# A change to a kernel

A Trainium2 kernel in Tile. Each change is traced through the code before it is run; then its result is given, and at the end why.

## The inputs

The reference program's inputs, by name, type and shape:

~~~text
x: float32 [16, 1024, 128]
adj: float32 [16, 1024, 1024]
L0_gnn_W: float32 [128, 256]
L0_gnn_b: float32 [128]
L1_gnn_W: float32 [128, 128]
L1_gnn_b: float32 [128]
L2_gnn_We1: float32 [2, 256, 128]
L2_gnn_be1: float32 [2, 128]
L2_gnn_We2: float32 [2, 128, 1]
L2_gnn_be2: float32 [2, 1]
L2_gnn_Wu1: float32 [2, 256, 256]
L2_gnn_bu1: float32 [2, 256]
L2_gnn_Wu2: float32 [2, 256, 128]
L2_gnn_bu2: float32 [2, 128]
L2_gnn_gamma: float32 [2, 128]
L2_gnn_beta: float32 [2, 128]
L3_gnn_W: float32 [128, 128]
L3_gnn_a: float32 [256, 1]
~~~

## The kernel

This version passes the check below. Parts that the changes do not touch are left out, as marked.

~~~python
from contextlib import ExitStack
from itertools import chain, islice
import concourse.bass as bass
import concourse.tile as tile
from concourse import mybir
from concourse.masks import make_identity
from concourse._compat import with_exitstack
F32 = mybir.dt.float32
F16 = mybir.dt.float16
FP8 = mybir.dt.float8e4
I32 = mybir.dt.int32
AF = mybir.ActivationFunctionType
OP = mybir.AluOpType
AX = mybir.AxisListType
LN_EPS = 1e-5
L1_SLOPE = 0.01
L3_ALPHA = 0.2
L3_NEG = -1.0e12
C_OFF = 320
C_DIAG = 480
S_SCALE = 256.0
SUM_MAX = 1.0e30
LN_MAX = 11.5
LANES = ("m", "a", "c")
N_SCRATCH = {"m": 5, "a": 4, "c": 5}
N_ROW = {"m": 2, "a": 2, "c": 1}
N_HID = 6
MORE_OFF = 4
MORE_DIAG = 0
MAIN_US = 243.0
FIRST_US = 118.0
LAST_US = 75.0
SPLIT = (0, 1, 0, 0, 1, 0, 1, 0)
# ... lines 34 to 56 left out
):
    nc = tc.nc
    B, N, D = x.shape
    P = 128
    T = N // P
    HALF = 512
    NH = N // HALF
    L = we1.shape[0]
    KB = wu1.shape[2] // P
    G = 32
    J = P // G
    Q = T // NH
    CK_OFF = (C_OFF + P - 1) // P
    CK_DIAG = (C_DIAG + P - 1) // P
    TAIL = C_OFF % P
    assert 2 * TAIL == P
    assert D == P and N % HALF == 0
    const = ctx.enter_context(tc.tile_pool(name="const", bufs=1))
    ident = const.tile([P, P], F32, name="ident")
    make_identity(nc, ident)
    w01_sb = const.tile([P, 3, D], F32, name="w01_sb")
    nc.sync.dma_start(w01_sb[:, :2], w0.rearrange("o (h d) -> o h d", h=2))
    nc.sync.dma_start(w01_sb[:, 2], w1)
    b0_bc = const.tile([P, D], F32, name="b0_bc")
    nc.scalar.dma_start(b0_bc, b0[None, :].broadcast_to([P, D]))
    we1_sb = const.tile([P, L, 2, D], F32, name="we1_sb")
    we2_sb = const.tile([P, L], F32, name="we2_sb")
    we2_rows = const.tile([P, L, D], F32, name="we2_rows")
    be1_sb = const.tile([P, L], F32, name="be1_sb")
    scale_sb = const.tile([P, L, 2], F32, name="scale_sb")
# ... lines 87 to 94 left out
    b1_bc = const.tile([P, D], F32, name="b1_bc")
    nc.scalar.dma_start(b1_bc, b1[None, :].broadcast_to([P, D]))
    be2_bc = const.tile([P, L], F32, name="be2_bc")
    nc.scalar.dma_start(be2_bc, be2.rearrange("l o -> o l").broadcast_to([P, L]))
    wu1_sb = const.tile([P, L, 2, KB * P], F32, name="wu1_sb")
    wu2_sb = const.tile([P, L, KB, D], F32, name="wu2_sb")
# ... lines 101 to 103 left out
    bu1_sb = const.tile([P, L, KB], F32, name="bu1_sb")
    bu2_sb = const.tile([P, L], F32, name="bu2_sb")
# ... lines 106 to 110 left out
    for name, v in (("gamma", gamma), ("beta", beta)):
        rows[name] = const.tile([P, L, D], F32, name=f"{name}_bc")
        for l in range(L):
            nc.scalar.dma_start(rows[name][:, l], v[l : l + 1, :].broadcast_to([P, D]))
    w3_sb = const.tile([P, D], F32, name="w3_sb")
    nc.scalar.dma_start(w3_sb, w3)
    a3_sb = const.tile([P, 2], F32, name="a3_sb")
    nc.scalar.dma_start(a3_sb, a3.rearrange("(h d) o -> d (h o)", h=2))
    half_neg = const.tile([P, T], F32, name="half_neg")
    nc.vector.memset(half_neg, -0.5)
    v3 = const.tile([P, 2], F32, name="v3")
    v3_bc = const.tile([P, P], F32, name="v3_bc")
    slide = const.tile([P, L, 2 * G - 1], F32, name="slide")
    nc.vector.memset(slide, 0.0)
    wT = w01_sb
    with tc.tile_pool(name="w_ps", bufs=1, space=bass.MemoryType.PSUM) as w_ps:
        wT_ps = w_ps.tile([P, 3, P], F32, name="wT_ps")
# ... lines 128 to 130 left out
    def fold_weights():
        signs = slide[:, :, G - 1]
        nc.scalar.activation(signs, we2_sb, AF.Sign)
        nc.vector.tensor_mul(we2_sb, we2_sb, signs)
        nc.vector.tensor_mul(be1_sb, be1_sb, we2_sb)
        nc.scalar.activation(we2_rows, we2_rows, AF.Abs)
        for l in range(L):
            nc.vector.tensor_mul(
                we1_sb[:, l], we1_sb[:, l], we2_rows[:, l, None, :].to_broadcast([P, 2, D])
            )
    unit = const.tile([P, 2, L], F32, name="unit")
    def spread_v3(i):
        nc.vector.tensor_copy(v3_bc, v3[:, i : i + 1].to_broadcast([P, P]))
    def scale_layer(i):
        for l in range(L):
            for v in (we1_sb[:, l], be1_sb[:, l : l + 1]):
                nc.vector.tensor_scalar(v, v, unit[:, i, l : l + 1], None, op0=OP.mult)
    def flat(t):
        return t.rearrange("p t d -> p (t d)")
    def over_t(v, n=T):
        return v[:, None, :].to_broadcast([P, n, D])
    class Layers:
        def __init__(self, work, lane, n_scratch, psum, banks):
            self.work, self.lane = work, lane
            self.homes, self.home = [(f"h{lane}", n_scratch)], 0
            self.psum, self.banks, self.turn_of = psum, banks, 0
        def scratch(self, name):
            tag, bufs = self.homes[self.home % len(self.homes)]
            self.home += 1
            more = T if tag == "hc" else 0
            tile = self.work.tile([P, T * P + more], F32, tag=tag, name=name, bufs=bufs)
            return tile[:, : T * P].rearrange("p (t d) -> p t d", d=P)
        def wide(self, name):
            tile = self.work.tile(
                [P, T * (P + 1)], F32, tag=f"h{self.lane}", name=name, bufs=dict(self.homes)[f"h{self.lane}"]
            )
            return tile.rearrange("p (t d) -> p t d", d=P + 1)
        def small(self, shape, tag, name):
            return self.work.tile(shape, F32, tag=f"{tag}{self.lane}", name=name)
        def one(self, name):
            tag, bufs = self.banks[self.turn_of % len(self.banks)]
            self.turn_of += 1
            return self.psum.tile([P, HALF], F32, tag=tag, name=name, bufs=bufs)
        def halves(self, name):
            for h in range(NH):
                ps = self.one(f"{name}_{h}").rearrange("p (t d) -> p t d", d=P)
                yield range(h * Q, (h + 1) * Q), ps
        def spread(self, src, name):
# ... lines 179 to 189 left out
            nc.vector.tensor_add(st[:, 1], st[:, 1], st[:, 2])
            nc.vector.tensor_scalar(st[:, 1], st[:, 1], 1.0 / D, LN_EPS, op0=OP.mult, op1=OP.add)
            nc.gpsimd.tensor_tensor(st[:, 2], st[:, 1], half_neg[:, :n], op=OP.pow)
            nc.vector.tensor_scalar(st[:, 0], st[:, 0], 0.5, None, op0=OP.mult)
            return st[:, 2], st[:, 0], st[:, 3]
        def normal(self, src, dst, func, name):
            rstd, mean, less = self.spread(src, name)
            nc.vector.scalar_tensor_tensor(less, mean, -1.0, rstd, op0=OP.mult, op1=OP.mult)
            for t in range(T):
                nc.scalar.activation(
                    dst[:, t], src[:, t], func, scale=rstd[:, t : t + 1], bias=less[:, t : t + 1]
                )
        def transposed(self, src, name, dst=None):
            dst = self.scratch(f"hT_{name}") if dst is None else dst
            for ts, ps in self.halves(f"tp_{name}"):
                for i, t in enumerate(ts):
                    nc.tensor.transpose(ps[:, i], src[:, t], ident)
                nc.scalar.activation(dst[:, ts[0] : ts[-1] + 1], ps, AF.Copy)
            return dst
        def pre_ln(self, xt, name, dst=None, dstT=None):
            h = self.scratch(f"h_{name}") if dst is None else dst
            self.normal(xt, h, AF.Relu, name)
            return self.transposed(h, name, dstT)
        def by_node(self, hT, w, name):
            for ts, ps in self.halves(f"bn_{name}"):
                for i, t in enumerate(ts):
                    nc.tensor.matmul(ps[:, i], hT[:, t], w, start=True, stop=True)
                yield slice(ts[0], ts[-1] + 1), ps
        def by_feature(self, hT, w, dst, name):
            for ts, ps in self.halves(f"bf_{name}"):
                sl = slice(ts[0], ts[-1] + 1)
                nc.tensor.matmul(ps, w, hT[:, sl], start=True, stop=True)
                nc.scalar.activation(dst[:, sl], ps, AF.Copy)
        def neighbours(self, mat, z, name):
            ps = self.one(f"nb_{name}")[:, :D]
            for k in range(T):
                nc.tensor.matmul(ps, mat[:, k], z[:, k], start=(k == 0), stop=(k == T - 1))
            return ps
        def both(self, hT, w, name):
            for t in range(0, hT.shape[1], 2):
                ps = self.one(f"bb_{name}_{t}").rearrange("p (t v d) -> p t v d", v=2, d=D)
                for i in range(2):
                    nc.tensor.matmul(
                        ps[:, i].rearrange("p v d -> p (v d)"), hT[:, t + i],
                        w.rearrange("p v d -> p (v d)"), start=True, stop=True,
                    )
                yield slice(t, t + 2), ps
        def layer0_own(self, xt, name):
            hT = self.pre_ln(xt, f"0_{name}")
            z = self.scratch(f"z0_{name}")
            own = self.scratch(f"own_{name}")
            for sl, ps in self.both(hT, wT[:, 0:2], f"0_{name}"):
                nc.scalar.activation(z[:, sl], ps[:, :, 1], AF.Copy)
                nc.vector.tensor_add(own[:, sl], ps[:, :, 0], over_t(b0_bc, 2))
            return z, own
        def layer0_tile(self, t, mat, z, own, rdeg, name):
            ps = self.neighbours(mat, z, f"0_{name}_{t}")
            nc.vector.scalar_tensor_tensor(
                own[:, t], ps, rdeg[:, t : t + 1], own[:, t], op0=OP.mult, op1=OP.add
            )
        def layer0_end(self, xt, own):
            nc.vector.scalar_tensor_tensor(xt, own, 0.0, xt, op0=OP.max, op1=OP.add)
        def layer1(self, xt, strip, rdeg, name):
            hT = self.pre_ln(xt, f"1_{name}")
            yield 6
            z = self.scratch(f"z1_{name}")
            for sl, ps in self.by_node(hT, wT[:, 2], f"z1_{name}"):
                nc.scalar.activation(z[:, sl], ps, AF.Copy)
            o = self.scratch(f"o1_{name}")
            for t in range(T):
                ps = self.neighbours(strip(t), z, f"1_{name}_{t}")
                nc.vector.scalar_tensor_tensor(
                    o[:, t], ps, rdeg[:, t : t + 1], b1_bc, op0=OP.mult, op1=OP.add
                )
                yield 2
            nc.vector.scalar_tensor_tensor(o, o, L1_SLOPE, o, op0=OP.mult, op1=OP.max)
            nc.vector.tensor_add(xt, xt, o)
        def update(self, l, xf, xfT, msgT, dst, name):
            h2 = flat(self.scratch(f"h2s_{name}")).rearrange("p (k n) -> p k n", k=KB)
            for kb in range(KB):
                ps = self.one(f"h2_{name}_{kb}")
                for i, src in enumerate((xfT, msgT)):
                    nc.tensor.matmul(
                        ps, wu1_sb[:, l, i, kb * P : (kb + 1) * P], src,
                        start=(i == 0), stop=(i == 1),
                    )
                nc.scalar.activation(h2[:, kb], ps, AF.Relu, bias=bu1_sb[:, l, kb : kb + 1])
                yield 2
            new = self.scratch(f"xn_{name}")[:, :Q]
            ps = self.one(f"xn_{name}")
            for kb in range(KB):
                nc.tensor.matmul(
                    ps, wu2_sb[:, l, kb], h2[:, kb], start=(kb == 0), stop=(kb == KB - 1)
                )
            nc.scalar.activation(flat(new), ps, AF.Identity, bias=bu2_sb[:, l : l + 1])
            yield 2
            ps = self.one(f"tx_{name}").rearrange("p (t d) -> p t d", d=P)
            for t in range(Q):
                nc.tensor.transpose(ps[:, t], new[:, t], ident)
            nc.vector.tensor_add(dst, ps, xf)
            yield 1
            rstd, mean, _ = self.spread(dst, f"y_{name}")
            for t in range(Q):
                nc.vector.tensor_scalar(
                    dst[:, t], dst[:, t], mean[:, t : t + 1], rstd[:, t : t + 1],
                    op0=OP.subtract, op1=OP.mult,
                )
            yield 2
            nc.vector.tensor_mul(dst, dst, over_t(rows["gamma"][:, l], Q))
            nc.vector.tensor_add(dst, dst, over_t(rows["beta"][:, l], Q))
            yield 1
        def score_terms(self, hT, i, name):
            ps = self.one(f"whc_ps_{name}")
            for t in range(T):
                nc.tensor.matmul(ps[:, t : t + 1], hT[:, t], v3[:, i : i + 1], start=True, stop=True)
            col = self.small([P, T], "wh1", f"whc_{name}")
            nc.vector.tensor_copy(col, ps[:, :T])
            row = self.scratch(f"whr_{name}")
            self.by_feature(hT, v3_bc, row, f"whr_{name}")
            return col, flat(row)
        def layer3(self, xt, row, name):
            hT = self.pre_ln(xt, f"3_{name}")
            yield 6
            wh = self.scratch(f"wh_{name}")
            for sl, ps in self.by_node(hT, w3_sb, f"wh_{name}"):
                nc.scalar.activation(wh[:, sl], ps, AF.Copy)
            wh1, wh2 = self.score_terms(hT, 0, name)
            yield 8
            o = self.scratch(f"o3_{name}")
            rsum = self.small([P, 2, T], "rsum", f"rsum_{name}")
            for t in range(T):
                at = row(t)
                own = at[:, t * P : (t + 1) * P]
                nc.vector.tensor_add(own, own, ident)
                e = flat(self.scratch(f"e_{name}_{t}"))
                nc.vector.scalar_tensor_tensor(
                    e, wh2, wh1[:, t : t + 1], at, op0=OP.add, op1=OP.mult
                )
                nc.vector.tensor_scalar(at, at, 0.0, L3_NEG, op0=OP.is_le, op1=OP.mult)
                nc.vector.scalar_tensor_tensor(e, e, L3_ALPHA, e, op0=OP.mult, op1=OP.max)
                nc.vector.tensor_add(e, e, at)
                nmax = self.small([P, 1], "nmax", f"nmax_{name}_{t}")
                nc.vector.tensor_reduce(nmax, e, axis=AX.X, op=OP.max, negate=True)
                nc.scalar.activation(e, e, AF.Exp, bias=nmax, accum_out=rsum[:, 0, t : t + 1])
                attT = self.scratch(f"attT_{name}_{t}")
                for ks, ps in self.halves(f"attT_ps_{name}_{t}"):
                    for i, k in enumerate(ks):
                        nc.tensor.transpose(ps[:, i], e[:, k * P : (k + 1) * P], ident)
                    nc.scalar.activation(attT[:, ks[0] : ks[-1] + 1], ps, AF.Copy)
                hp = self.neighbours(attT, wh, f"3_{name}_{t}")
                nc.vector.reciprocal(rsum[:, 1, t : t + 1], rsum[:, 0, t : t + 1])
                nc.scalar.activation(o[:, t], hp, AF.Copy, scale=rsum[:, 1, t : t + 1])
                yield 5
            self.layer3_end(xt, o, name)
        def layer3_end(self, xt, o, name):
            neg = self.scratch(f"neg_{name}")
            nc.vector.tensor_scalar(neg, o, 0.0, None, op0=OP.min)
            nc.scalar.activation(neg, neg, AF.Exp)
            nc.vector.scalar_tensor_tensor(o, o, 0.0, neg, op0=OP.max, op1=OP.add)
            nc.vector.scalar_tensor_tensor(xt, o, -1.0, xt, op0=OP.add, op1=OP.add)
    OFF = [(t, s) for t in range(T) for s in range(t + 1, T)]
    BUCKETS = OFF + [(s, s) for s in range(T)]
    INDEX = {ts: i for i, ts in enumerate(BUCKETS)}
    RUNS = (
# ... lines 354 to 357 left out
    GROUPS = [tuple((t, s) for s, lo, hi in g for t in range(lo, hi)) for g in RUNS]
    DIAG = [tuple((s, s) for s in range(h * Q, (h + 1) * Q)) for h in range(NH)]
    GROUPS = [DIAG[0], *GROUPS, DIAG[1]]
    SECOND = min(k for k, g in enumerate(GROUPS) if any(max(tu) >= Q for tu in g))
    FIRST = max(k for k, g in enumerate(GROUPS) if any(min(tu) < Q for tu in g))
    assert sorted(sum(GROUPS, ())) == sorted(BUCKETS)
    def slots(t, s):
        return (C_DIAG, CK_DIAG) if t == s else (C_OFF, CK_OFF)
    class Batch:
        builds = iter(())
    L3_ROWS = ((0, 3), (3, 6), (6, 8))
    class Lane(Layers):
        fine = None
        def layer3(self, xt, strip, zero, name):
            hT = self.pre_ln(xt, f"3_{name}")
            yield 6
            wh = self.wide(f"wh_{name}")
            nc.vector.memset(wh[:, :, D : D + 1], 1.0)
            for sl, ps in self.by_node(hT, w3_sb, f"wh_{name}"):
                nc.scalar.activation(wh[:, sl, :D], ps, AF.Copy)
            wh2, wh1 = self.score_terms(hT, 1, name)
            yield 6
            o = self.scratch(f"o3_{name}")
            rsum = self.small([P, 2, T], "rsum", f"rsum_{name}")
            for lo, hi in L3_ROWS:
                n = hi - lo
                sums = self.one(f"hp_{name}_{lo}")[:, : n * (D + 1)]
                zero(sums)
                sums = sums.rearrange("p (t d) -> p t d", d=D + 1)
                for k in range(0, T, 2):
                    at = strip(k, lo, hi)
                    e = flat(self.scratch(f"e_{name}_{lo}_{k}"))[:, : 2 * n * P]
                    e = e.rearrange("p (k n) -> p k n", k=2)
                    for i in range(2):
                        if lo <= k + i < hi:
                            own = at[:, i, (k + i - lo) * P : (k + i + 1 - lo) * P]
                            nc.vector.tensor_add(own, own, ident)
                        nc.vector.scalar_tensor_tensor(
                            e[:, i], wh1[:, lo * P : hi * P], wh2[:, k + i : k + i + 1], at[:, i],
                            op0=OP.add, op1=OP.mult,
                        )
                    nc.vector.scalar_tensor_tensor(e, e, L3_ALPHA, e, op0=OP.mult, op1=OP.max)
                    nc.scalar.activation(e, e, AF.Exp)
                    nc.vector.scalar_tensor_tensor(e, at, 0.0, e, op0=OP.is_gt, op1=OP.mult)
                    for i in range(2):
                        for t in range(n):
                            nc.tensor.matmul(
                                sums[:, t], e[:, i, t * P : (t + 1) * P], wh[:, k + i, : D + 1],
                                start=False, stop=True, skip_group_check=True,
                            )
                    yield 1.2 * n
                nc.vector.tensor_copy(rsum[:, 0, lo:hi], sums[:, :, D])
                nc.vector.reciprocal(rsum[:, 1, lo:hi], rsum[:, 0, lo:hi])
                for t in range(n):
                    nc.scalar.activation(
                        o[:, lo + t], sums[:, t, :D], AF.Copy, scale=rsum[:, 1, lo + t : lo + t + 1]
                    )
            self.sums_seen(rsum, name)
            self.layer3_end(xt, o, name)
        def sums_seen(self, rsum, name):
            seen = self.small([P, T], "seen", f"seen_{name}")
            nc.vector.tensor_tensor(seen, rsum[:, 0], rsum[:, 1], op=OP.max)
            nc.vector.tensor_scalar(seen, seen, SUM_MAX, None, op0=OP.is_le)
            one = self.small([P, 1], "seen1", f"seen1_{name}")
            nc.vector.tensor_reduce(one, seen, axis=AX.X, op=OP.min)
            nc.vector.tensor_tensor(self.fine, self.fine, one, op=OP.min)
    class Edges:
        def __init__(self, stack):
            self.work = stack.enter_context(tc.tile_pool(name="work", bufs=2))
            self.con = stack.enter_context(tc.tile_pool(name="con", bufs=1))
            self.hot = stack.enter_context(tc.tile_pool(name="hot", bufs=1))
            self.dram = stack.enter_context(
                tc.tile_pool(name="dram", bufs=2, space=bass.MemoryType.DRAM)
            )
            self.psum = stack.enter_context(
                tc.tile_pool(name="psum", bufs=1, space=bass.MemoryType.PSUM)
            )
            own = {"m": ("pre", 2), "a": ("a", 1), "c": ("c", 1)}
            self.m, self.a, self.c = (
                Lane(self.work, v, N_SCRATCH[v], self.psum, [own[v]]) for v in LANES
            )
            self.up = [
                Lane(self.work, "m", N_SCRATCH["m"], self.psum, [(f"acc{h}", 1)]) for h in range(NH)
            ]
            self.own, self.rows_of, self.n_rows = own, {}, 0
            self.constants()
        def bank(self, tag, name):
            return self.psum.tile([P, HALF], F32, tag=tag, name=name)
        def acc(self, h, name):
            ps = self.psum.tile([P, HALF], F32, tag=f"acc{h}", name=name)
            self.zero(ps)
            return ps
        def zero(self, ps):
            nc.tensor.matmul(ps, self.zero16, self.iota2[:, : ps.shape[1]], start=True, stop=True)
        def constants(self):
            con = self.con
            self.eye16 = con.tile([P, P], F16, name="eye16")
            nc.vector.tensor_copy(self.eye16, ident)
            self.zero16 = con.tile([P, P], F16, name="zero16")
            nc.vector.memset(self.zero16, 0.0)
            self.ones16 = con.tile([P, 1], F16, name="ones16")
            nc.vector.memset(self.ones16, 1.0)
            self.iota2 = con.tile([P, HALF], F16, name="iota2")
            self.tri2 = con.tile([P, P], F16, name="tri2")
            self.low2 = con.tile([P, P], F16, name="low2")
            odd = con.tile([P, CK_DIAG], F32, name="odd")
            i0 = self.a.scratch("i0").bitcast(I32)[:, :Q]
            nc.gpsimd.iota(i0, pattern=[[2, HALF]], base=0, channel_multiplier=0)
            nc.vector.tensor_copy(self.iota2, i0)
            i1 = self.a.scratch("i1").bitcast(I32)[:, 0]
            nc.gpsimd.iota(i1, pattern=[[1, P]], base=0, channel_multiplier=-1)
            nc.vector.tensor_scalar(self.low2, i1, 0.0, 2.0, op0=OP.is_gt, op1=OP.mult)
            nc.vector.tensor_add(self.tri2, self.low2, ident)
            i2 = self.a.scratch("i2").bitcast(I32)[:, 0, :CK_DIAG]
            nc.gpsimd.iota(i2, pattern=[[2 * P, CK_DIAG]], base=1, channel_multiplier=2)
            nc.vector.tensor_copy(odd, i2)
            iota_off = con.tile([P, CK_OFF * P], F16, name="iota_off")
            nc.vector.tensor_copy(iota_off[:, :C_OFF], self.iota2[:, :C_OFF])
            nc.vector.tensor_copy(iota_off[:, C_OFF:], self.iota2[:, C_OFF - TAIL : C_OFF])
            odd_off = con.tile([P, CK_OFF], F32, name="odd_off")
            nc.vector.tensor_copy(odd_off, odd[:, :CK_OFF])
            last = odd_off[TAIL:, CK_OFF - 1 : CK_OFF]
            nc.vector.tensor_scalar(last, last, -2.0 * TAIL, None, op0=OP.add)
            self.iota = {True: self.iota2, False: iota_off}
            self.odd = {True: odd, False: odd_off}
            self.c.fine = con.tile([P, 1], F32, name="fine")
            nc.vector.memset(self.c.fine, 1.0)
            self.srow = con.tile([P, CK_DIAG * P], F32, name="srow")
            nc.vector.memset(self.srow, 0.0)
            self.most = con.tile([P, 2], F32, name="most")
            nc.vector.memset(self.most, 0.0)
        def scaled(self):
# ... lines 490 to 500 left out
            self.slide = con.tile([P, L, 2 * G - 1], F16, name="slide16")
            nc.vector.tensor_copy(self.slide, slide)
            self.be2 = con.tile([P, L], F32, name="be2_s")
            nc.vector.tensor_scalar(self.be2, be2_bc, 0.5, None, op0=OP.mult)
            self.down = con.tile([P, L], F32, name="down")
            nc.vector.tensor_scalar(self.down, unit[:, 1], 0.5, None, op0=OP.mult)
        def scale_terms(self):
# ... lines 508 to 510 left out
            lim = work.tile([P, L], F32, tag="deg", name="lim_x")
            nc.vector.memset(lim, LN_MAX)
            for l in range(1, L):
                nc.vector.scalar_tensor_tensor(
                    lim[:, l : l + 1], top[:, l - 1, 0:1], LN_MAX, top[:, l - 1, 1:2],
                    op0=OP.mult, op1=OP.add,
                )
            mag = self.a.scratch("mag")[:, : 2 * L].rearrange("p (l h) d -> p l h d", h=2)
# ... lines 519 to 526 left out
            bnd = work.tile([P, L], F32, tag="end", name="bnd")
            nc.vector.tensor_reduce(
                bnd, ps[:, : 2 * L].rearrange("p (l h) -> p l h", h=2), axis=AX.X, op=OP.add
            )
            nc.scalar.activation(lim, be1_sb, AF.Abs)
# ... lines 532 to 534 left out
            exp = work.tile([L, 4], F32, tag="cnt", name="exp")
            bits = exp.bitcast(I32)
            nc.vector.tensor_reduce(exp[:, 0:1], ps[:L, :P], axis=AX.X, op=OP.max)
            nc.vector.tensor_single_scalar(bits[:, 1:2], bits[:, 0:1], 23, op=OP.logical_shift_right)
            nc.vector.tensor_scalar(bits[:, 1:2], bits[:, 1:2], -1.0, 268.0, op0=OP.mult, op1=OP.add)
            nc.vector.tensor_scalar(bits[:, 1:2], bits[:, 1:2], 187.0, 67.0, op0=OP.min, op1=OP.max)
            nc.vector.tensor_scalar(bits[:, 2:3], bits[:, 1:2], -1.0, 254.0, op0=OP.mult, op1=OP.add)
            nc.vector.tensor_single_scalar(bits[:, 1:3], bits[:, 1:3], 23, op=OP.logical_shift_left)
            sel = work.tile([L, 2, L], F32, tag="wid", name="sel")
# ... lines 544 to 547 left out
            ones = work.tile([L, P], F32, tag="rank", name="ones")
# ... lines 549 to 555 left out
            self.be1 = self.con.tile([P, L, D], F32, name="be1_rows")
# ... lines 557 to 562 left out
        def load(self, lane, src, name):
            r = self.row(lane, name)
            nc.sync.dma_start(r, src)
            return r
        def row(self, lane, name):
            homes = self.rows_of.get(lane, lane)
            v = homes[self.n_rows % len(homes)]
            self.n_rows += 1
            return self.work.tile([P, T, P], F32, tag=f"row{v}", name=name, bufs=N_ROW[v])
        def alone(self, lane, others):
            v = lane.lane
            lane.banks = [self.own[w] for w in others or v]
            lane.homes = [(f"h{w}", N_SCRATCH[w]) for w in others or v]
            self.rows_of[v] = others or v
        def columns(self, mat, t):
            return mat[:, t * P : (t + 1) * P].rearrange("(k p) n -> p k n", p=P)
        def kept(self, t, tag, name):
            copy = self.dram.tile([P, T, P], F32, tag=tag, name=name)
            nc.sync.dma_start(copy, t)
            return copy
        def back(self, t, copy):
            nc.sync.dma_start(t, copy)
            return t
        def first(self, b):
            s = self.next = Batch()
            lane, name = self.a, f"{b}"
            xt = self.work.tile([P, T, D], F32, tag="x", name=f"x_{b}")
            nc.sync.dma_start(xt, x[b].rearrange("(t p) d -> p t d", p=P))
            z, own = lane.layer0_own(xt, name)
            yield 8
            s.adjT = self.dram.tile([N, N], F32, tag="adjT", name=f"adjT_{b}", bufs=3)
            has = self.work.tile([P, len(BUCKETS), P], FP8, tag="has", name=f"has_{b}", bufs=1)
            deg = self.work.tile([P, 2, T], F32, tag="deg", name=f"deg_{b}")
            rdeg = deg[:, 1]
            for t in range(T):
                at = self.load(
                    "a", adj[b, t * P : (t + 1) * P, :].rearrange("p (k n) -> p k n", n=P),
                    f"at_{b}_{t}",
                )
                ct = self.load("a", self.columns(adj[b], t), f"ct_{b}_{t}")
                turned = lane.scratch(f"tn_{b}_{t}")
                nc.scalar.activation(turned, at, AF.Copy, accum_out=deg[:, 0, t : t + 1])
                nc.vector.reciprocal(rdeg[:, t : t + 1], deg[:, 0, t : t + 1])
                for ks, ps in lane.halves(f"tn_{b}_{t}"):
                    for i, k in enumerate(ks):
                        nc.tensor.transpose(ps[:, i], at[:, k], ident)
                    nc.scalar.activation(turned[:, ks[0] : ks[-1] + 1], ps, AF.Copy)
                nc.sync.dma_start(self.columns(s.adjT, t), turned)
                parts = [(INDEX[t, t], t, t + 1)]
                if t + 1 < T:
                    parts.append((INDEX[t, t + 1], t + 1, T))
                for i, lo, hi in parts:
                    nc.vector.tensor_tensor(
                        has[:, i : i + hi - lo], ct[:, lo:hi], turned[:, lo:hi],
                        op=OP.logical_or, saturate=False,
                    )
                yield 2
                lane.layer0_tile(t, ct, z, own, rdeg, name)
                yield 2
            lane.layer0_end(xt, own)
            self.count(s, has, name)
            yield 2
            yield from lane.layer1(
                xt, lambda t: self.load("a", self.columns(s.adjT, t), f"l1_{b}_{t}"), rdeg, name
            )
            s.xf = self.work.tile([P, T, D], F32, tag="xf0", name=f"xf0_{b}", bufs=1)
            s.xT = self.kept(lane.pre_ln(xt, f"2_{name}", dst=s.xf), "xT", f"xT0_{b}")
            s.x = self.kept(xt, "x", f"xk_{b}")
            yield 6
            yield from self.build(s, has, name)
        def count(self, s, has, name):
            nb, no = len(BUCKETS), len(OFF)
            pc = self.a.one(f"pc_{name}")
            for i in range(nb):
                nc.tensor.matmul(pc[:, i : i + 1], has[:, i], self.ones16, start=True, stop=True)
            s.cnt = self.work.tile([P, nb], F16, tag="cnt", name=f"cnt_{name}")
            nc.vector.tensor_copy(s.cnt, pc[:, :nb])
            po = self.a.one(f"po_{name}")
            nc.tensor.matmul(po[:, :nb], self.low2, s.cnt, start=True, stop=True)
            s.mid = self.work.tile([P, nb], F32, tag="mid", name=f"mid_{name}")
            s.wid = self.work.tile([P, nb], F32, tag="wid", name=f"wid_{name}")
            end = self.work.tile([P, nb], F32, tag="end", name=f"end_{name}")
            nc.vector.tensor_scalar(s.wid, s.cnt, -1.0, None, op0=OP.add)
            nc.vector.scalar_tensor_tensor(
                s.mid, po[:, :nb], -1.0, s.wid, op0=OP.mult, op1=OP.subtract
            )
            nc.vector.tensor_sub(end, s.cnt, s.mid)
            top = self.work.tile([P, 2], F32, tag="top", name=f"top_{name}")
            nc.vector.tensor_reduce(top[:, 0:1], end[:, :no], axis=AX.X, op=OP.max)
            nc.vector.tensor_reduce(top[:, 1:2], end[:, no:], axis=AX.X, op=OP.max)
            nc.vector.tensor_tensor(self.most, self.most, top, op=OP.max)
        def hot_tile(self, what, t, u, n, name):
            kind, bufs = ("d", T + MORE_DIAG) if t == u else ("o", len(OFF) + MORE_OFF)
            return self.hot.tile(
                [P, n], FP8, tag=f"{what}{kind}", name=f"{what}_{name}", bufs=bufs
            )
        def rows_hot(self, s, t, u, name):
            ck, i = slots(t, u)[1], INDEX[t, u]
            far = self.work.tile([P, HALF], F16, tag="far", name=f"far_{name}")
            nc.scalar.activation(
                far[:, : ck * P], self.iota[t == u][:, : ck * P], AF.Abs, bias=s.mid[:, i : i + 1]
            )
            on = self.hot_tile("on", t, u, ck * P, name)
            nc.vector.tensor_scalar(
                on, far[:, : ck * P], s.wid[:, i : i + 1], None, op0=OP.is_le, saturate=False
            )
            return on
        def turned(self, hot, ck, name):
            ps = self.a.one(name)
            for k in range(ck):
                nc.tensor.matmul(
                    ps[:, k * P : (k + 1) * P], hot[:, k * P : (k + 1) * P], self.eye16,
                    start=True, stop=True,
                )
            return ps
        def build(self, s, has, name):
            s.on, s.onT, s.om, s.omT = {}, {}, {}, {}
            yield 0
            for g, grp in enumerate(GROUPS):
# ... lines 682 to 690 left out
                rank = self.work.tile([P, Q, P], F16, tag="rank", name=f"rank_{name}_{g}")
# ... lines 692 to 717 left out
        def split(self, lane, l, h, xfT, name):
            self.parts[h] = parts = self.work.tile(
                [P, 2, Q, 2, D], F16, tag=f"part{h}", name=f"part_{name}_{h}", bufs=1
            )
            for sl, ps in lane.both(xfT, we1_sb[:, l], f"{name}_{h}"):
                nc.vector.tensor_add(ps[:, :, 1], ps[:, :, 1], over_t(self.be1[:, l], 2))
                nc.scalar.activation(parts[:, 0, sl], ps, AF.Copy)
                nc.vector.tensor_sub(parts[:, 1, sl], ps, parts[:, 0, sl])
                yield 1
        def round(self, s, l, name, before, after):
            msg = self.msg = [self.acc(0, f"msg_{name}_0"), None]
            self.late, parts, beside = [], [], before
            old, new = None, self.Group(self, s, l, 0, msg, name)
            def behind(i):
                if i == 0 and old:
                    old.scores()
                    parts.extend((old, part) for part in range(Q))
                elif parts:
                    g, part = parts.pop(0)
                    g.scatter(part)
                if len(self.late) > 1:
                    self.late.pop(0)()
            def flush():
                while self.late:
                    self.late.pop(0)()
            for k in range(len(GROUPS)):
                while any(tu not in s.om for g in GROUPS[: k + 2] for tu in g):
                    yield next(s.builds)
                g = new
                g.load_adj()
                if k + 1 < len(GROUPS):
                    new = self.Group(self, s, l, k + 1, msg, name)
                if k == SECOND:
                    yield from beside
                    msg[1] = self.acc(1, f"msg_{name}_1")
                for i in range(Q):
                    g.gather(i)
                    if i == 0 and parts:
                        h, part = parts.pop(0)
                        h.scatter(part)
# ... lines 758 to 772 left out
        class Group:
            def __init__(self, path, s, l, k, msg, name):
# ... lines 775 to 777 left out
                self.c, self.ck = slots(*self.grp[0])
                self.nd = 1 if self.diag else 2
                self.rows = self.nd * Q
                self.per = self.rows // J
                self.hid, self.done, self.sc = [], 0, None
                self.runs = []
                for i, (t, u) in enumerate(self.grp):
                    if i and self.grp[i - 1] == (t - 1, u):
                        self.runs[-1][1] = i + 1
                    else:
                        self.runs.append([i, i + 1])
            def load_adj(self):
# ... lines 790 to 807 left out
            def gather(self, i):
# ... lines 809 to 811 left out
                for d in range(self.nd):
                    pre = path.m.one(f"pre_{self.name}_{i}_{d}")
                    for v, node, hot in ((d, t, on), (1 - d, u, om)):
                        for k in range(2):
                            nc.tensor.matmul(
                                pre[:, :c], path.parts[node // Q][:, k, node % Q, v], hot[:, :c],
                                start=(hot is on and k == 0),
                                stop=(hot is om and k == 1),
                            )
                    if not self.diag:
                        hid = path.work.tile(
                            [P, 2, C_OFF], F16, tag="hid", name=f"hid_{self.name}_{i}_{d}", bufs=N_HID
                        )
                    elif i % 2 == 0:
# ... lines 826 to 828 left out
                        hid = self.two[:, 0]
                    else:
                        hid = self.two[:, 1]
                    nc.scalar.activation(hid[:, 0, :c], pre[:, :c], AF.Relu)
                    nc.vector.scalar_tensor_tensor(
                        hid[:, 1, :c], pre[:, :c], 0.0, hid[:, 0, :c], op0=OP.max, op1=OP.subtract
                    )
                    self.hid.append(hid)
            def dots(self):
                if self.sc is None:
                    self.sc = self.path.bank("sc", f"sc_{self.name}")
                while len(self.hid) - self.done >= J:
                    r = self.done // J
                    order = [(1, J - 1)] + [(0, g) for g in range(J)] + [(1, g) for g in range(J - 1)]
                    with ExitStack() as behind:
                        for n, (v, g) in enumerate(order):
                            ins = nc.tensor.matmul(
                                self.sc[g * G : (g + 1) * G, : self.c],
                                self.path.slide[:, self.l, G - 1 - r : 2 * G - 1 - r],
                                self.hid[self.done + g][:, v, : self.c],
                                start=(r == 0 and (v, g) in order[: J]),
                                stop=(r == self.per - 1 and (v, g) in order[J:]),
                            )
                            if n == 0:
                                behind.enter_context(tc.issue_after(ins.ins))
                    self.done += J
            def ends(self):
                row, once = self.path.srow, self.c if self.diag else self.c - TAIL
                parts = [(row[:, :once], self.sc[:, :once])]
                if not self.diag:
                    parts.append((
                        row[:, once : self.ck * P].rearrange("p (i n) -> p i n", i=2),
                        self.sc[:, None, once : self.c].to_broadcast([P, 2, TAIL]),
                    ))
                for dst, src in parts:
                    nc.scalar.activation(
                        dst, src, AF.Tanh, bias=self.path.be2[:, self.l : self.l + 1],
                        scale=self.path.down[:, self.l : self.l + 1],
                    )
            def scores(self):
                path, ck, per, name = self.path, self.ck, self.per, self.name
                row = path.srow
                pt = path.bank("sc", f"pt_{name}")
                for k in range(ck):
                    nc.tensor.transpose(pt[:, k * P : (k + 1) * P], row[:, k * P : (k + 1) * P], ident)
                pt = pt[:, : ck * P].rearrange("p (c r) -> p c r", r=G)[:, :, :per]
                u = path.work.tile([P, CK_DIAG * J * 2], F32, tag="u", name=f"u_{name}")
                u = u[:, : ck * J * per]
                u2 = u.bitcast(F16).rearrange("p (c r h) -> p c r h", r=per, h=2)
                nc.scalar.activation(u2[:, :, :, 1], pt, AF.Copy, scale=S_SCALE)
                nc.vector.scalar_tensor_tensor(
                    u2[:, :, :, 0], pt, S_SCALE, u2[:, :, :, 1], op0=OP.mult, op1=OP.subtract
                )
                if not self.diag:
                    again = u2[TAIL:, (ck - 1) * J :]
                    nc.vector.tensor_copy(again[:, :, :, 1], again[:, :, :, 0])
                u = u.rearrange("p (k g r) -> p k g r", g=J, r=per)
                self.val, self.ps = {}, [None] * self.nd
                for d in range(self.nd):
                    for i in range(Q):
                        if i % 2 == 0:
                            pair = flat(path.m.scratch(f"val_{name}_{d}_{i}")).rearrange(
                                "p (d c n) -> p d c n", d=2, n=P
                            )
                        j = i * self.nd + d
                        right = (self.s.omT if d else self.s.onT)[self.grp[i]]
                        v = u[:, :, j % J, j // J : j // J + 1]
                        nc.vector.tensor_tensor(
                            pair[:, i % 2, :ck], right[:, :ck], v.to_broadcast([P, ck, P]), op=OP.mult
                        )
                        self.val[d, i] = pair[:, i % 2]
            def scatter(self, part):
                each = self.rows // Q
                for j in range(part * each, (part + 1) * each):
                    d, i = j // Q, j % Q
                    if i == 0:
                        self.ps[d] = self.path.bank("p", f"p_{self.name}_{d}").rearrange(
                            "p (k n) -> p k n", n=P
                        )
                    left = (self.s.onT if d else self.s.omT)[self.grp[i]]
                    halves = self.val[d, i].bitcast(F16)
                    halves = halves.rearrange("p c (n h) -> p c n h", h=2)
                    terms = [(k, h) for k in range(self.ck) for h in (1, 0)]
                    if not self.diag:
                        terms.pop()
                    for k, h in terms:
                        nc.tensor.matmul(
                            self.ps[d][:, i], left[:, k], halves[:, k, :, h],
                            start=(k, h) == terms[0], stop=(k, h) == terms[-1],
                        )
                    if i == Q - 1:
                        upd = self.path.work.tile(
                            [P, Q, P], F32, tag="upd", name=f"upd_{self.name}_{d}"
                        )
                        nc.vector.scalar_tensor_tensor(
                            upd, self.ps[d], S_SCALE, self.adj[:, d * Q : (d + 1) * Q],
                            op0=OP.add, op1=OP.mult,
                        )
                        self.path.late.append(lambda d=d, upd=upd: self.messages(d, upd))
            def messages(self, d, upd):
                def message(mb, up, lo, hi):
                    h = lo // Q
                    nc.tensor.matmul(
                        self.msg[h][:, (lo - h * Q) * P : (hi - h * Q) * P],
                        self.xf[mb // Q][:, mb % Q], up,
                        start=False, stop=True, skip_group_check=True,
                    )
                if d:
                    for i, (t, u) in enumerate(self.grp):
                        message(t, upd[:, i], u, u + 1)
                else:
                    for lo, hi in self.runs:
                        t, u = self.grp[lo]
                        message(u, upd[:, lo:hi], t, t + hi - lo)
        def halves_of(self, tile):
            return [tile[:, h * Q : (h + 1) * Q] for h in range(NH)]
        def off(self, msg, dst):
            nc.scalar.activation(flat(dst), msg, AF.Copy, scale=0.5 / S_SCALE)
# ... lines 947 to 960 left out
        def main(self, s, b):
# ... lines 962 to 965 left out
            s.xf, s.xT = self.halves_of(s.xf), self.halves_of(s.xT)
            before = iter(())
            for l in range(L):
                name = f"{b}_{l}"
                if l + 1 == L:
                    yield from self.round(s, l, name, before, lambda: iter(()))
                    break
                xf = [
                    self.work.tile([P, Q, D], F32, tag=f"xf{l + 1}_{h}", name=f"xf_{name}_{h}", bufs=1)
                    for h in range(NH)
                ]
                copy = self.halves_of(
                    self.dram.tile([P, T, P], F32, tag="xT", name=f"xTk_{name}")
                )
                def half(h):
                    return self.between(
                        l, h, self.msg[h], s.xf[h], s.xT[h], xf[h], copy[h], f"{name}_{h}"
                    )
                yield from self.round(s, l, name, before, lambda: half(0))
                before = half(1)
                s.xf, s.xT = xf, copy
            s.pairs = [self.c.scratch(f"xm_{b}_{h}") for h in range(NH)]
            for h in range(NH):
                self.off(self.msg[h], s.pairs[h][:, Q:])
        def last(self, s, b):
            def strip(k, lo, hi):
                n = (hi - lo) * P
                at = flat(self.row("c", f"a3_{b}_{lo}_{k}"))[:, : 2 * n].rearrange("p (k n) -> p k n", k=2)
                nc.sync.dma_start(
                    at, s.adjT[k * P : (k + 2) * P, lo * P : hi * P].rearrange("(k p) n -> p k n", p=P)
                )
                return at
            lane = self.c
            new = lane.scratch(f"y_{b}")
            for h, dst in enumerate(self.halves_of(new)):
                xT, msgT = self.halves_of(s.pairs[h])
                self.back(xT, s.xT[h])
                yield from lane.update(L - 1, s.xf[h], xT, msgT, dst, f"{b}_{L - 1}_{h}")
            xt = self.back(self.work.tile([P, T, D], F32, tag="x", name=f"xb_{b}"), s.x)
            nc.vector.tensor_add(xt, xt, new)
            yield from lane.layer3(xt, strip, self.zero, f"{b}")
            nc.sync.dma_start(out[b].rearrange("(t p) d -> p t d", p=P), xt)
        def run(self):
            self.alone(self.a, "amcam")
            first = self.first(0)
            next(first)
            self.scaled()
            for us in first:
                if us == 0:
                    break
            self.alone(self.a, "")
            self.a.banks = [self.own["c"], self.own["a"]]
            self.next.builds = first
            done = None
            for b in range(B):
                s = self.next
                lanes = [(self.main(s, b), MAIN_US)]
                if b:
                    self.a.banks = [self.own["a"]]
                    lanes.append((self.last(done, b - 1), LAST_US))
                if b + 1 < B:
                    lanes.append((chain(s.builds, self.first(b + 1)), FIRST_US))
                else:
                    self.c.banks = [self.own["c"], self.own["a"]]
                self.weave(lanes)
                done = s
            self.alone(self.c, "cmamc")
            for _ in self.last(done, B - 1):
                pass
        def weave(self, lanes):
            out_of = [[0.0, i, gen, us] for i, (gen, us) in enumerate(lanes)]
            while out_of:
                least = min(out_of, key=lambda v: v[:2])
                us = next(least[2], None)
                if us is None:
                    out_of.remove(least)
                else:
                    least[0] += us / least[3]
    class Pairs(Layers):
        def __init__(self, stack):
            work = stack.enter_context(tc.tile_pool(name="work_d", bufs=2))
            psum = stack.enter_context(
                tc.tile_pool(name="psum_d", bufs=2, space=bass.MemoryType.PSUM)
            )
            super().__init__(work, "", 12, psum, [("one", 2)])
            self.big = stack.enter_context(tc.tile_pool(name="big_d", bufs=1))
            self.n_row = 0
        def pair_hidden(self, h, aT, col):
            if SPLIT[self.n_row % len(SPLIT)]:
                nc.scalar.activation(h, aT, AF.Relu, bias=col)
            else:
                nc.vector.tensor_scalar(h, aT, col, 0.0, op0=OP.add, op1=OP.max)
            self.n_row += 1
        def edge(self, l, xf, xfT, name):
            aT = self.work.tile([P, T, P], F32, tag="aT", name=f"aT_{name}", bufs=1)
            self.by_feature(xfT, we1_sb[:, l, 0], aT, f"a_{name}")
            aT = flat(aT)
            nc.vector.tensor_scalar(aT, aT, be1_sb[:, l : l + 1], None, op0=OP.add)
            bT = self.work.tile([P, T, P], F32, tag="bT", name=f"bT_{name}", bufs=1)
            self.by_feature(xfT, we1_sb[:, l, 1], bT, f"b_{name}")
            bT = flat(bT)
            msg = self.psum.tile([P, NH, HALF], F32, tag="msg", name=f"msg_{name}", bufs=1)
            for mb in range(T):
                sc = self.psum.tile([P, NH, HALF], F32, tag="sc", name=f"sc_{name}_{mb}")
# ... lines 1070 to 1084 left out
                upd = self.work.tile([P, N], F32, tag="upd", name=f"upd_{name}_{mb}")
# ... lines 1086 to 1095 left out
        def batch(self, b):
# ... lines 1097 to 1099 left out
            xt = self.work.tile([P, T, D], F32, tag="x", name="xd", bufs=1)
            nc.sync.dma_start(xt, xb)
            at = self.big.tile([P, T, N], F32, tag="adj", name="adj_d")
            nc.sync.dma_start(at, ab)
            deg = self.work.tile([P, T], F32, tag="deg", name="deg_d")
            nc.vector.tensor_reduce(deg, at, axis=AX.X, op=OP.add)
            rdeg = self.work.tile([P, T], F32, tag="rdeg", name="rdeg_d")
            nc.vector.reciprocal(rdeg, deg)
            adjT = self.adjT = self.big.tile([P, T, N], F32, tag="adjT", name="adjT_d")
            for k in range(T):
                for ts, ps in self.halves(f"aT_d_{k}"):
# ... lines 1111 to 1114 left out
                    )
            z, own = self.layer0_own(xt, "d")
            for t in range(T):
                self.layer0_tile(t, at[:, :, t * P : (t + 1) * P], z, own, rdeg, "d")
            self.layer0_end(xt, own)
            for _ in self.layer1(xt, lambda t: adjT[:, :, t * P : (t + 1) * P], rdeg, "d"):
                pass
            xf = self.scratch("xf_d")
            xfT = self.pre_ln(xt, "2_d", dst=xf)
            for l in range(L):
# ... lines 1125 to 1127 left out
                nc.vector.tensor_copy(flat(msgT), msg)
                new = self.scratch(f"y_{name}")
                for h in range(NH):
                    sl = slice(h * Q, (h + 1) * Q)
                    for _ in self.update(
                        l, xf[:, sl], xfT[:, sl], msgT[:, sl], new[:, sl], f"{name}_{h}"
                    ):
                        pass
                xf = new
                if l + 1 < L:
                    xfT = self.transposed(xf, f"xf_{name}")
# ... lines 1139 to 1142 left out
    flag = const.tile([1, 1], I32, name="flag")
    with ExitStack() as stack:
        path = Edges(stack)
        path.run()
        over = path.work.tile([P, 3], F32, name="over")
# ... lines 1148 to 1151 left out
        ones = path.work.tile([P, 1], F32, name="ones_over")
        nc.vector.memset(ones, 1.0)
        nc.tensor.matmul(ps[:1, :3], ones, over, start=True, stop=True)
        nc.vector.tensor_reduce(over[:1, 0:1], ps[:1, :3], axis=AX.X, op=OP.max)
        nc.vector.tensor_scalar(flag, over[:1, 0:1], 0.5, None, op0=OP.is_gt)
    full = nc.values_load(
# ... lines 1158 to 1166 left out
_INS = [
# ... lines 1168 to 1171 left out
_OUTS = [((16, 1024, 128), "float32")]
def kernel(**inputs):
# ... lines 1174 to 1180 left out
    for name in _INS:
        a = _np.ascontiguousarray(inputs[name])
        arrays[f"in_{name}_dram"] = a
        args.append(nc.dram_tensor(f"in_{name}_dram", a.shape, _mybir.dt.from_np(a.dtype), kind="ExternalInput").ap())
    for i, (shape, dtype) in enumerate(_OUTS):
        dt = _mybir.dt.from_np(_np.dtype(dtype))
        args.append(nc.dram_tensor(f"out_{i}_dram", shape, dt, kind="ExternalOutput").ap())
# ... lines 1188 to 1193 left out
~~~

## The check

Each version is built for the chip and then run in the instruction-level simulator with its race detector on. The run must end, and the outputs must be finite and agree with the reference within bounds. A version can fail by a data race, a semaphore race, a deadlock, NaN or inf, wrong values, a read of memory that it has not written, or a refusal by the build. The simulator fills memory that was never written with NaN and refuses most reads of bytes that still belong to an earlier tile. Tile gives a tile its slot at its first write; tiles of one tag take their slots in the order in which the code first writes them, while other ready work may be reordered; a deadlock over slots is found when the kernel is built.

## Change 1, to the kernel above

~~~diff
--- before.py
+++ after.py
@@ -248,7 +248,7 @@
                 own[:, t], ps, rdeg[:, t : t + 1], own[:, t], op0=OP.mult, op1=OP.add
             )
         def layer0_end(self, xt, own):
-            nc.vector.scalar_tensor_tensor(xt, own, 0.0, xt, op0=OP.max, op1=OP.add)
+            nc.gpsimd.scalar_tensor_tensor(xt, own, 0.0, xt, op0=OP.max, op1=OP.add)
         def layer1(self, xt, strip, rdeg, name):
             hT = self.pre_ln(xt, f"1_{name}")
             yield 6
@@ -263,7 +263,7 @@
                 )
                 yield 2
             nc.vector.scalar_tensor_tensor(o, o, L1_SLOPE, o, op0=OP.mult, op1=OP.max)
-            nc.vector.tensor_add(xt, xt, o)
+            nc.gpsimd.tensor_tensor(xt, xt, o, op=OP.add)
         def update(self, l, xf, xfT, msgT, dst, name):
             h2 = flat(self.scratch(f"h2s_{name}")).rearrange("p (k n) -> p k n", k=KB)
             for kb in range(KB):
@@ -612,7 +612,7 @@
                 if t + 1 < T:
                     parts.append((INDEX[t, t + 1], t + 1, T))
                 for i, lo, hi in parts:
-                    nc.vector.tensor_tensor(
+                    nc.gpsimd.tensor_tensor(
                         has[:, i : i + hi - lo], ct[:, lo:hi], turned[:, lo:hi],
                         op=OP.logical_or, saturate=False,
                     )
@@ -1002,7 +1002,7 @@
                 self.back(xT, s.xT[h])
                 yield from lane.update(L - 1, s.xf[h], xT, msgT, dst, f"{b}_{L - 1}_{h}")
             xt = self.back(self.work.tile([P, T, D], F32, tag="x", name=f"xb_{b}"), s.x)
-            nc.vector.tensor_add(xt, xt, new)
+            nc.gpsimd.tensor_tensor(xt, xt, new, op=OP.add)
             yield from lane.layer3(xt, strip, self.zero, f"{b}")
             nc.sync.dma_start(out[b].rearrange("(t p) d -> p t d", p=P), xt)
         def run(self):
~~~

### Trace

1. The hunks, in order.
 - `layer0_end`: `scalar_tensor_tensor(xt, own, 0.0, xt, max, add)` moves from VectorE to GpSimd. It reads `own` and `xt` and writes `xt`, `[128,8,128]` F32.
 - `layer1`: the last `tensor_add(xt, xt, o)` becomes a GpSimd `tensor_tensor` add, same operands.
 - `first`: the `logical_or` writing `has` (FP8) from `ct` and `turned` (F32) moves to GpSimd.
 - `last`: `xt += new` moves to GpSimd.
 - No tag, shape, index, `bufs` count or hand-written semaphore changes.

2. Does any moved operand lie in PSUM? The Trainium skill's PSUM page bars GpSimd from it.
 - `own` is `self.scratch(f"own_{name}")` and `o` is `self.scratch(f"o1_{name}")`; `scratch` takes from `self.work`, an SBUF pool.
 - `xt` is `self.work.tile(... tag="x")`.
 - `ct` is `self.row`, also `self.work`, and `turned` is `lane.scratch`.
 - `new` is `lane.scratch(f"y_{b}")`, and `has` is a `self.work` tile.
 - In `layer0_tile` the PSUM operand `ps` stays with `nc.vector`. All moved operands are SBUF.

3. Is the `has` write complete and in bounds? `OFF` has 28 pairs and `BUCKETS` 36.
 - t=0: parts are (INDEX[0,0]=28, 0, 1) and (INDEX[0,1]=0, 1, 8), giving `has[:,28:29]` from one block and `has[:,0:7]` from seven.
 - t=3: INDEX[3,3]=31, and INDEX[3,4]=7+6+5=18 with four blocks, 18:22.
 - t=7: only INDEX[7,7]=35, giving 35:36.
 - The 36 blocks are covered as before, and source and destination shapes match.

4. Are the bytes of `turned` final when GpSimd reads them? Two writers exist: the copy with `accum_out=deg` and then, per half, `nc.scalar.activation(turned[:, ks[0] : ks[-1] + 1], ps, AF.Copy)`. At t=0, `turned[:,1:8]` spans both halves. Tile records a read after write against both and waits on ScalarE. `ct` comes from a DMA tracked the same way. The DMA to `s.adjT` only reads `turned`, so it does not conflict.

5. Who reads `has` next? `count` uses `nc.tensor.matmul(pc[:, i : i + 1], has[:, i], self.ones16, ...)` on TensorE, now waiting on a GpSimd tick rather than a VectorE one. The values must be 0 or 1: `logical_or` gives 1.0 or 0.0, both exact in FP8, so `saturate=False` alters nothing. GpSimd arithmetic being fp32 is enough, as no rounding is involved.

6. Can GpSimd read `xt` or `own` half-written? In `layer0_end`, the last `own[:, t]` is written by VectorE at t=7 and `xt` by a DMA. Both are cross-engine edges drawn by Tile. The next reader is `pre_ln(xt, "1_...")`: `spread` is partly left out, while `normal` reads `src[:, t]` on ScalarE. Those are cross-engine edges too. The in-place `xt` uses the same element for input and output, so no shifted overlap arises.

7. The GpSimd neighbours: `spread` issues `nc.gpsimd.tensor_tensor(st[:, 2], ..., op=OP.pow)`. The skill's GPSIMD page warns that one Pool instruction may read stale bytes that a different core wrote in the preceding one. Every moved access covers the same partitions on both sides, so core k reads only its own 16 partitions. The pow and the residual add are also linked through VectorE work. Closed.

8. Could the longer GpSimd queue close a cycle over slots? `has` has `bufs=1`. The batch b+1 write must wait for the last reader in `build` of batch b. All of that build's code is written before the next `first`: for batch 0, `chain(s.builds, self.first(b + 1))` puts the rest of it ahead, and each later batch ends its own `first` with its build. The release therefore needs only earlier instructions. `row` tags for `at` and `ct` in steady state share tag `rowa` with two slots: pair t+1 needs pair t's readers, namely the copy with `accum_out`, the transposes, the `has` op and `layer0_tile`, all written earlier. The engine changed but the order of first writes did not.

9. Are the instructions legal on GpSimd? `tensor_tensor` there already appears with F32 and `pow`; the add is the form the skill names. For FP8 output with `logical_or`, and for `scalar_tensor_tensor` with an immediate 0.0, the Trainium skill does not say either way. Its stated refusals are PSUM operands and 64-bit tiles for the integer add; neither applies.

10. In `last`, `xt` is filled by `self.back`, `new` by both `update` calls (`dst` halves 0:4 and 4:8, final write `beta` on VectorE). Readers are `layer3` and the final `layer3_end`. The sum `xt + new` is the same fp32 add. The shared SBUF port with VectorE is a lock that costs time only.

11. The arithmetic, extents and slot order are unchanged and each new cross-engine edge is a tracked one. The riskiest new access is the GpSimd `logical_or` into FP8 `has`, closed for data by its 0/1 values and by Tile's edge to the `pc` matmul. The remaining doubt is builder acceptance of `gpsimd.scalar_tensor_tensor`. The forecast is a pass.

Verdict before the run: it passes the check (chance of passing: 76 in 100).

### Result

The version was refused by the build.

~~~text
AssertionError: tensor_tensor on nc.gpsimd: logical_or with in0 dt.float32, in1 dt.float32 and out dt.float8e4 has no Pool-engine datapath: with a floating-point out the Pool engine runs only pow, or add, subtract and mult on floating-point inputs (neuron-cc: NCC_IBIR766 "the Pool engine only supports pow/add/subtract/mult for float TensorTensor", or NCC_IXCG966 / NCC_IXCG083 when in0 is a 32- or 64-bit integer); use nc.vector.tensor_tensor
  line 1189, in kernel: tile_four_gnn_layers(tc, *args)
  line 1146, in tile_four_gnn_layers: path.run()
  line 1013, in run: for us in first:
  line 615, in first: nc.gpsimd.tensor_tensor(
~~~

## Trying a fix

The message refuses a Pool `tensor_tensor` with `logical_or`, float32 inputs and a float8e4 output: with a floating-point output that engine runs only `pow`, `add`, `subtract` and `mult`. The third hunk made this call, at line 615 in `first`, where `ct` and `turned` are F32 and `has` is FP8. `path.run()` reaches it in the first batch at t=0, so the build stops before `layer0_end`. `has` has to receive 0 or 1, because `count` sums it through `pc`. `ct` and `turned` hold the entries of `adj` themselves, so a plain `add` would give their sum and `mult` their product, neither of which is in general 0 or 1. No permitted single operation replaces the or, so this call returns to VectorE. The two moved residual sums, in `layer1` and `last`, use `add` on F32 and are within the rule; the other moved call is a `scalar_tensor_tensor`, which the message does not name.

~~~diff
--- before.py
+++ after.py
@@ -613,5 +613,5 @@
                     parts.append((INDEX[t, t + 1], t + 1, T))
                 for i, lo, hi in parts:
-                    nc.gpsimd.tensor_tensor(
+                    nc.vector.tensor_tensor(
                         has[:, i : i + hi - lo], ct[:, lo:hi], turned[:, lo:hi],
                         op=OP.logical_or, saturate=False,
~~~

The `logical_or` is again the VectorE instruction of the passing kernel, so this refusal goes. No slot or space total changes. The two residual sums use a permitted `add`. The risk is a second refusal hidden by the first: `layer0_end` still puts `max` and `add` in one GpSimd `scalar_tensor_tensor`, and the builder had not reached it. That doubt outweighs anything in the ordering, which Tile tracks. Chance of passing: 60 in 100.

The patched version was refused by the build.

~~~text
ValueError: I-558: Engine Pool is invalid for TensorScalarPtr instruction. Must be DVE. A scalar_tensor_tensor runs only on the Vector engine (DVE), and the compiler refuses the program. Use nc.vector.scalar_tensor_tensor
  line 1146, in tile_four_gnn_layers: path.run()
  line 1013, in run: for us in first:
  line 622, in first: lane.layer0_end(xt, own)
  line 251, in layer0_end: nc.gpsimd.scalar_tensor_tensor(xt, own, 0.0, xt, op0=OP.max, op1=OP.add)
~~~

### A second try, on top of the first

The first fault is gone: the build passes the `has` call and stops at line 622, where `first` calls `layer0_end`. That call stands after the loop over t, so the first refusal hid it. The new message says that a `scalar_tensor_tensor` runs only on the Vector engine; the first hunk had put this one on GpSimd, at line 251. It computes max(`own`, 0.0) and adds `xt`. The repair has to give the same sum without the fused form on Pool. The maximum can be taken in place by a VectorE `tensor_scalar`, since nothing reads `own` after `layer0_end`, in `first` or in `Pairs.batch`. The residual sum then is a GpSimd `tensor_tensor` with `add` on F32, which the first message allows, so the addition stays where the change put it. No other printed `scalar_tensor_tensor` is on GpSimd.

~~~diff
--- before.py
+++ after.py
@@ -249,5 +249,6 @@
             )
         def layer0_end(self, xt, own):
-            nc.gpsimd.scalar_tensor_tensor(xt, own, 0.0, xt, op0=OP.max, op1=OP.add)
+            nc.vector.tensor_scalar(own, own, 0.0, None, op0=OP.max)
+            nc.gpsimd.tensor_tensor(xt, xt, own, op=OP.add)
         def layer1(self, xt, strip, rdeg, name):
             hT = self.pre_ln(xt, f"1_{name}")
~~~

Both new instructions have forms used elsewhere: `layer3_end` has a one-operation `tensor_scalar`, and the `layer1` sum has the same GpSimd add. The fp32 result is unchanged, and no tile is added. Tile orders the add after the maximum and `pre_ln` after the add. The `own` slot is released after the GpSimd read, which needs only earlier instructions. The remaining risk is in the sums of `layer1` and `last`, which the build has not yet reached. Chance of passing: 91 in 100.

The patched version passed the check.

The patched version passes, which confirms that both refusals are gone; it was not run on a chip. The patch cures both. It gives up the mask's move and takes the maximum off GpSimd, leaving three F32 adds there. An extra VectorE instruction now writes `own` before the add. That nothing in `Pairs.batch` reads `own` afterwards rests on its printed lines; some of its later lines are left out. Restoring the fused call in `layer0_end` to `nc.vector` would be another place to mend, but would give up that add's move too.

## Why change 1 failed

Two rules decide the case, and both come from the build's messages. A `tensor_tensor` that leaves VectorE for GpSimd has to use an operation which that engine has for its dtypes, and the mask's `logical_or` into FP8 has none. A `scalar_tensor_tensor` has to stay on VectorE, whatever its operations and dtypes. Before the change both calls were on `nc.vector`, where neither rule refuses them. The faults came in order because the first stopped the build inside the `t` loop, ahead of the second.

On a chip. The build refuses this version, so no program exists and nothing reaches a chip.

On a chip. The build refuses this version, so no program exists and nothing reaches a chip.

The trace in hindsight. Step 9 went wrong. It asked about FP8 output with `logical_or` and about `scalar_tensor_tensor`, and closed because the two refusals it could list did not apply. That took a missing rule for permission. Its precedent, `nc.gpsimd.tensor_tensor(st[:, 2], st[:, 1], half_neg[:, :n], op=OP.pow)`, supports only `pow` in a `tensor_tensor`: legality depends on the kind of instruction, and on the operation as well as the dtypes.

Step 5 says that fp32 arithmetic on GpSimd "is enough". That can speak only for the values; exact 0 and 1 do not give the engine a datapath for the operation. Step 11 then closed the `logical_or` "for data" by its values and by Tile's edge, neither of which bears on legality, and left its legality open without naming it. It placed the remaining doubt on `gpsimd.scalar_tensor_tensor` alone. That doubt was sound, since the second run refused exactly this call, but the forecast of a pass gave it too little weight and missed the refusal that came first.

To carry over. When an instruction moves from VectorE to GpSimd, check first that its kind may run there: a `scalar_tensor_tensor` may not. For a `tensor_tensor`, check the operation together with its input and output dtypes: with a floating-point output the builder accepts only `pow`, or add, subtract and mult on floating-point inputs. An existing `pow` call there does not show that a logical operation is accepted.
